# A change to a kernel

A Trainium2 kernel in raw Bass. Each change is traced through the code before it is run; then its result is given, and at the end why.

## The inputs

From the reference program:

~~~python
kernel_name = 'mk_xattn_ffn_d1_seqx_r4_129f37'
~~~

The reference program's inputs, by name, type and shape:

~~~text
x: float32 [4, 512, 512]
ctx_1024: float32 [4, 512, 256]
L0_xattn_Wq: float32 [128, 256]
L0_xattn_bq: float32 [128]
L0_xattn_Wk: float32 [128, 256]
L0_xattn_bk: float32 [128]
L0_ffn_gate_cp: float32 [8134]
L0_ffn_up_cp: float32 [8134]
L0_ffn_down_cp: float32 [8134]
~~~

## The kernel

This version passes the check below. Parts that the changes do not touch are left out, as marked.

~~~python
import numpy as np
import concourse.bass as bass
from concourse import mybir
from contextlib import ExitStack
BF16 = mybir.dt.np(mybir.dt.bfloat16)
B, TOK, HID, CTX, DK, INTER = 4, 512, 512, 256, 128, 2048
NCTRL = int(INTER * HID / 128.9)
STEP = (NCTRL - 1) / (INTER * HID - 1)
PERIOD = 1 / STEP
P = 128
NT = HID // P
CLS = 4
MT = INTER // P
G_NODES = 4 * CLS + 1
G_FN = 2 * G_NODES
G_K = 3 * G_FN
TAPS = 8
POWERS = 4
WROWS = TAPS * POWERS
D_EDGES = (0, 45, 73, 105, 138, 171, 202, 229, 266, 301, 327, 367, 399, 430, 458, 498, 526, 555, 593, 624, 655, 687,
           718, 744, 777, 813, 844, 875, 916, 942, 976, 1009, 1040, 1071, 1108, 1137, 1175, 1198, 1232, 1259, 1298,
           1327, 1364, 1391, 1430, 1460, 1489, 1519, 1552, 1585, 1617, 1649, 1684, 1719, 1753, 1785, 1814, 1848,
           1878, 1914, 1947, 1977, 2009, 2048)
D_CELLS = len(D_EDGES) - 1
D_NODES = len(D_EDGES)
D_LIVE = 64
D_FIRST = (68, None, 8, 38)
BLK = 48
SHIFT = 71
STRIP = CLS * BLK
ROOM = 256
PAIRS = MT // 2
RES = 2 * CLS + PAIRS
EARLY, FILL = 10, 3
HALF = 64
QUAD = 32
ORDER = [CLS * w + a for pair in ((1, 3), (0, 2)) for a in range(CLS) for w in pair]
GROUPS = (range(0, 8), range(8, 12), range(12, 16))
WIDTH = PERIOD / 4
S2, S3 = 256.0, 2048.0
EPS = 1e-5
def hermite(u):
    return 2 * u**3 - 3 * u**2 + 1, u**3 - 2 * u**2 + u, 3 * u**2 - 2 * u**3, u**3 - u**2
def basis_at(pos, nodes):
    c = np.clip(np.searchsorted(nodes, pos, side="right") - 1, 0, len(nodes) - 2)
    width = nodes[c + 1] - nodes[c]
    out = np.zeros((len(pos), 2 * len(nodes)))
    for k, h in enumerate(hermite((pos - nodes[c]) / width)):
        out[np.arange(len(pos)), 2 * c + k] = h * (width / WIDTH if k % 2 else 1)
    return out, c
TAP_VALUE = 0.5 * np.array([[0, -1, 2, -1], [2, 0, -5, 3], [0, 1, 4, -3], [0, 0, -1, 1]])
TAP_SLOPE = 0.5 * np.array([[-1, 4, -3, 0], [0, -10, 9, 0], [1, 8, -9, 0], [0, -2, 3, 0]]) * WIDTH * STEP
def node_taps(t):
    k = np.floor(t).astype(np.int64)
    f = (t - k)[..., None] ** np.arange(4)
    return control(k[..., None] + np.arange(-1, 3)), np.stack([f @ TAP_VALUE.T, f @ TAP_SLOPE.T], -2)
def control(k):
    return np.clip(k, 0, NCTRL - 1)
def cell_residual(pos, left, right, knot):
    inside = (knot > left) & (knot < right)
    knot = np.where(inside, knot, right)
    width = right - left
    _, _, value, slope = hermite((pos - left) / width)
    x, e = np.maximum(pos - knot, 0) * STEP, (right - knot) * STEP
    r2 = x**2 - (value * e**2 + slope * 2 * e * width * STEP)
    r3 = x**3 - (value * e**3 + slope * 3 * e**2 * width * STEP)
    return np.where(inside, r2, 0) * S2, np.where(inside, r3, 0) * S3
# ... lines 68 to 89 left out
def blocks(w):
    return D_FIRST[w] + np.arange(BLK) if D_FIRST[w] is not None else np.append(np.arange(BLK // 2), np.arange(P - BLK // 2, P))
def constants():
# ... lines 93 to 106 left out
    taps = np.stack([np.tile(control(knot[rows[a].ravel()] + np.arange(-2, TAPS - 2)[:, None]), (POWERS, 1)) for a in range(CLS)])
# ... lines 108 to 111 left out
    pick = np.zeros((CLS, POWERS, TAPS, 2, P))
# ... lines 113 to 123 left out
        mid, half = (phase.max() + phase.min()) / 2, (phase.max() - phase.min()) / 2
# ... lines 125 to 161 left out
    for m in range(MT):
# ... lines 163 to 166 left out
        basis[:, m] = np.concatenate([placed[:, QUAD * q:QUAD * (q + 1)] for q in (w, (w + 1) % CLS)], 1)
        if not np.isclose(basis[:, m].sum(), full.sum()):
            raise ValueError("a tile's cells outside its class")
        spread[k, m, np.arange(P)] = 0.5 / S2
# ... lines 171 to 177 left out
    c["d_spread"] = np.tile(spread.reshape(HALF, INTER), (2, 1)).astype(BF16)
    c["d_r2"], c["d_r3"] = (r.reshape(P, MT * STRIP).astype(np.float16) for r in (r2, r3))
    return c, at, hidden, tiles
def xattn_spline_ffn_kernel(nc: bass.Bass, d, out: bass.AP):
    f32, f32r, bf16, fp16 = mybir.dt.float32, mybir.dt.float32r, mybir.dt.bfloat16, mybir.dt.float16
    ALU, ACT, AX = mybir.AluOpType, mybir.ActivationFunctionType, mybir.AxisListType
    ctx = ExitStack()
    with ctx:
        def sb(name, shape, dt, stack=ctx):
            return stack.enter_context(nc.sbuf_tensor(name, shape, dt))
        def sem(name):
            return ctx.enter_context(nc.semaphore(name))
        wqk = sb("wqk", [P, 2, CTX // P, DK], f32)
        bqk = sb("bqk", [DK, 2], f32)
        masks = sb("masks", [P, P + 3 + G_K], f32)
        thrice, zp = sb("thrice", [P, G_K], f32r), sb("zp", [P, 2, TOK], f32r)
        ident, g_winlow, g_low = masks[:, 0:P], masks[:, P:P + 1], masks[0:G_K, P + 1:P + 3]
        g_basis = sb("g_basis", [P, CLS, QUAD], f32)
        neghalf = sb("neghalf", [P, NT], f32)
# ... lines 197 to 223 left out
        weighted = sb("weighted", [P, 2, HID], f32, prep)
        pick = sb("pick", [P, 2, P], bf16, prep)
        sb("pad", [P, MT * STRIP - 3 * HID - P], f32, prep)
        warm = sb("warm", [P, HID], bf16, prep)
# ... lines 228 to 234 left out
        sb("pad6", [P, 2 * HID], f32, prep)
        r2g, r3g = (sb(n, [P, INTER], fp16, prep) for n in ("r2g", "r3g"))
        knots = sb("knots", [P, 5, HID], f32, prep)
        spread = sb("spread", [P, MT, P], bf16, prep)
# ... lines 239 to 241 left out
        again = ExitStack()
        sb("pad2", [P, MT * ROOM + 2 * CLS * G_K + 4 * HID + INTER], f32, again)
        rd3 = sb("rd3", [P, MT * STRIP], fp16, again)
        rd2 = sb("rd2", [P, MT * STRIP], fp16, again)
# ... lines 246 to 255 left out
        def in_blocks(row, w):
            if D_FIRST[w] is None:
                return bass.AP(tensor=row.tensor, offset=row.offset,
                               ap=[list(row.ap[0]), [P, CLS], [P - BLK // 2, 2], [1, BLK // 2]])
            return row.rearrange("p (g n) -> p g n", g=CLS)[:, :, D_FIRST[w]:D_FIRST[w] + BLK]
        def pieces(dst, row, w):
            dst, row = (x.rearrange("p (g n) -> p g n", g=CLS) for x in (dst, row))
            if D_FIRST[w] is not None:
                return [(dst, row[:, :, D_FIRST[w]:D_FIRST[w] + BLK])]
            half = BLK // 2
            return [(dst[:, :, 0:half], row[:, :, 0:half]), (dst[:, :, half:BLK], row[:, :, P - half:P])]
        def in_tiles(psum):
            return psum[0:G_K, :].rearrange("p (w n) -> p w n", w=CLS)
        bank = [ctx.enter_context(nc.psum_tensor(f"bank{n}", [P, 512], f32)) for n in range(8)]
        gbank, ubank, obank = bank[0:2], bank[2:4], bank[0:4]
        zgbank, zdbank = bank[4], bank[5]
        basis_bank = (zgbank, zdbank)
        abank = bank[6:8]
        names = """wqk_in bqk_in ident_in basis_in ctx_in x_in xt_in gwin_in uwin_in pick_in power_in coef_in r_in rd_in dnode_in dbasis_in
            knot_in out_stored
            consts_set warm_set turn_set win_hi win_split power_done node_mm node_hi node_done
            jump_sums jump_k2 jump_c jump_d jump_hi jump_split res_mm res_mul res_done
            dtap_mul dtap_sum dv_hi dv_done
            qk_mm qk_done energy_mm max_done exp_done rinv_done prob_done pT_mm ph_done pl_done
            stats1 mv1_done ve1_done rstd1_done nmr_done xh_done xsplit_done xm_mm xm_scaled x1_added
            stats2 mv2_done ve2_done rstd2_done xn2_done xn2T_mm xn2t_copied xn2r_done
            x1_kept zp_mm zp_hi zp_done zg_mm zg_hi zg_done g_mm u_mm silu_done mult_done ih_done basis_mm odd_hi odd_done zd_hi zd_done
            out_mm out_added"""
        s = {n: sem(n) for n in names.split()}
        def first(b):
            return isinstance(b, int) and b == 0
        def attention_only(st):
            st.constants()
# ... lines 289 to 294 left out
            for r in range(2):
                st.residual(r)
            for t in range(3, 7):
                st.keep_warm(t)
            for r in range(2):
                st.spread(r)
            st.residual(2)
            st.keep_warm(7)
            st.residual(3)
            for t in range(8, 10):
                st.keep_warm(t)
# ... lines 306 to 309 left out
            for r in range(4, 6):
                st.residual(r)
            st.stats(0)
            st.spread(4)
# ... lines 314 to 321 left out
            for t in range(2):
                st.softmax(0, t)
            st.residual(6)
            for t in range(2):
                st.energy(0, t)
# ... lines 327 to 332 left out
            st.scale(0)
            st.residual(7)
            st.energy(0, 2)
            st.mean_shift(0)
# ... lines 337 to 343 left out
            for t in range(2):
                st.add_xm(0, t)
            st.residual(8)
            st.add_xm(0, 2)
            for r in range(9, 11):
                st.residual(r)
            st.spread(8)
            st.add_xm(0, 3)
            for r in range(11, 13):
                st.residual(r)
            for t in range(2):
                st.prob_t(0, t)
            st.spread(9)
            st.keep_warm(10)
            for t in range(2, 4):
                st.prob_t(0, t)
            for t in range(11, 13):
                st.keep_warm(t)
            st.cast_t(0, 0)
            st.residual(13)
            st.cast_t(0, 1)
            st.keep_warm(13)
            for t in range(3):
                st.xm(0, t)
            st.residual(14)
            st.xm(0, 3)
            st.residual(15)
            st.spread(10)
            st.keep_warm(14)
            st.spread(11)
            for t in range(15, 20):
                st.keep_warm(t)
            st.spread(12)
            st.norm_t(0, 0)
            st.cast_t(0, 2)
            st.norm_t(0, 1)
            st.spread(13)
            st.norm_t(0, 2)
            st.cast_t(0, 3)
            st.norm_t(0, 3)
            for r in range(14, 16):
                st.spread(r)
        def ffn(st, b, a=None):
            st.project(b)
            if a is not None:
                st.between(a)
            else:
                st.replicate(b)
            for m in range(4):
                st.activate(b, m)
            if a is not None:
                st.qk(a)
            for m in range(4):
                st.gate_up(b, m)
            for m in range(4):
                st.round_inter(b, m)
            for m in range(4, 8):
                st.activate(b, m)
                st.gate_up(b, m)
                st.round_inter(b, m)
            if a is not None:
                for t in range(2):
                    st.energy(a, t)
                    st.softmax(a, t)
            st.gate_up(b, 8)
            if a is not None:
                st.energy(a, 2)
                st.softmax(a, 2)
            st.gate_up(b, 9)
            if a is not None:
                st.energy(a, 3)
                st.softmax(a, 3)
            st.down_basis(b, 0)
            if a is not None:
                st.scale(a)
            for m in range(8, 10):
# ... lines 420 to 424 left out
            st.round_inter(b, 10)
            if a is not None:
                st.prob_t(a, 0)
            st.gate_up(b, 11)
            if a is not None:
                st.split_prob(a, 0)
            st.activate(b, 11)
            st.round_inter(b, 11)
            if a is not None:
                st.prob_t(a, 1)
            st.gate_up(b, 12)
            st.activate(b, 12)
            st.round_inter(b, 12)
            if a is not None:
                st.split_prob(a, 1)
            st.gate_up(b, 13)
            if a is not None:
                st.prob_t(a, 2)
            st.activate(b, 13)
            st.round_inter(b, 13)
            st.gate_up(b, 14)
            if a is not None:
                st.prob_t(a, 3)
                st.split_prob(a, 2)
# ... lines 449 to 452 left out
            st.round_inter(b, 15)
            if a is not None:
                st.split_prob(a, 3)
                st.split_x(a)
# ... lines 457 to 461 left out
            st.down(b, 1, range(0, 16))
            if a is not None:
                st.stats(a)
                for t in range(3):
# ... lines 466 to 468 left out
                    st.add_xm(a, t)
            st.down_split(b)
            if a is not None:
                for t in range(2, 4):
                    st.add_xm(a, t)
                st.xm(a, 3)
            st.down(b, 2, range(0, 16))
            for t in range(2):
                st.down_tail(b, t)
            st.down(b, 3, range(0, 16))
            if a is not None:
                st.cast_t(a, 0)
                st.norm_t(a, 0)
                for t in range(1, 3):
                    st.cast_t(a, t)
                st.norm_t(a, 1)
            st.down_tail(b, 2)
            if a is not None:
                for t in range(2, 4):
                    st.norm_t(a, t)
            st.down_tail(b, 3)
            if a is not None:
                st.cast_t(a, 3)
        def program(eng, st):
            attention_only(st)
            with eng.Fori(0, B - 1) as b:
                ffn(st, b, b + 1)
            ffn(st, B - 1)
        block = ctx.enter_context(nc.Block())
        @block.sync
        def _(sp):
            def load(dst, name, signal):
                sp.dma_start(dst, d[name]).then_inc(s[signal], 16)
            load(win[:, 0, HID // 2:HID], "g_win", "gwin_in")
            load(win[:, 0, 0:HID // 2], "g_node", "gwin_in")
            load(win[:, 1, 0:HID // 2], "u_node", "uwin_in")
            load(win[:, 1, HID // 2:HID], "u_win", "uwin_in")
            load(r3g[:], "g_r3", "r_in")
            load(masks[:], "ident", "ident_in")
            load(pick[:].rearrange("p k n -> p (k n)"), "g_pick", "pick_in")
            load(r2g[:], "g_r2", "r_in")
            load(power[:], "g_power", "power_in")
            load(wqk[:, 0], "wqT", "wqk_in")
            load(coef[:], "g_coef", "coef_in")
            load(wqk[:, 1], "wkT", "wqk_in")
            sp.dma_start(ctxT[:], d["ctxT"][0]).then_inc(s["ctx_in"], 16)
            load(bqk[:, 1:2], "bk", "bqk_in")
            load(bqk[:, 0:1], "bq", "bqk_in")
            sp.dma_start(x[:], d["x"][0]).then_inc(s["x_in"], 16)
            sp.dma_start(xT[:], d["xT"][0]).then_inc(s["xt_in"], 16)
            load(knots[:].rearrange("p w n -> p (w n)"), "d_knot", "knot_in")
            load(spread[:].rearrange("p m n -> p (m n)"), "d_spread", "knot_in")
            load(d_coef[:].rearrange("p k n -> p (k n)"), "d_coef", "dnode_in")
            load(g_basis[:].rearrange("p a n -> p (a n)"), "g_basis", "basis_in")
            load(d_u[:].rearrange("p m n -> p (m n)"), "d_basis", "dbasis_in")
            load(d_pt[:].rearrange("p k n -> p (k n)"), "d_node", "dnode_in")
            sp.wait_ge(s["res_mul"], 4 * CLS)
            load(rd2[:], "d_r2", "rd_in")
            load(rd3[:], "d_r3", "rd_in")
            def store(b, t):
                sp.wait_ge(s["out_added"], NT * b + t + 1)
                sp.dma_start(out[bass.ds(b, 1), t].rearrange("a p n -> (a p) n"), xres[:, t]).then_inc(s["out_stored"], 16)
            def fetch(src, b):
                return d[src][bass.ds(b, 1)].rearrange("a p t n -> (a p) t n")
            def batch(b, more):
                sp.wait_ge(s["xn2_done"], NT * (b + 1))
                sp.wait_ge(s["x1_kept"], b + 1)
                sp.dma_start(x[:], fetch("x", b + 1)).then_inc(s["x_in"], 16)
                sp.wait_ge(s["xn2T_mm"], NT * (b + 1))
                sp.dma_start(xT[:], fetch("xT", b + 1)).then_inc(s["xt_in"], 16)
                if more:
                    sp.wait_ge(s["qk_mm"], 2 * b + 4)
                    sp.dma_start(ctxT[:], fetch("ctxT", b + 2)).then_inc(s["ctx_in"], 16)
                for t in range(NT):
                    store(b, t)
            sp.wait_ge(s["qk_mm"], 2)
            sp.dma_start(ctxT[:], d["ctxT"][1]).then_inc(s["ctx_in"], 16)
            with sp.Fori(0, B - 2) as b:
                batch(b, True)
            batch(B - 2, False)
            for t in range(NT):
                store(B - 1, t)
            sp.wait_ge(s["out_stored"], 16 * NT * B + 1)
        @block.scalar
        def _(act):
            class Stages:
                def constants():
                    pass
                def keep_warm(i):
                    pass
                def split_windows(a):
                    act.wait_ge(s[("gwin_in", "uwin_in")[a]], 2 * 16)
                    nc.scalar.activation(win_h[:, a], win[:, a], ACT.Copy).then_inc(s["win_hi"], 1)
                def qk(b):
                    for n in range(2):
                        act.wait_ge(s["qk_mm"], 2 * b + n + 1)
                        if n == 0:
                            act.wait_ge(s["bqk_in"], 2 * 16)
                            if not (isinstance(b, int) and b == 0):
                                act.wait_ge(s["x1_added"], NT * b)
                        nc.scalar.activation(qk_[:, n], abank[n][:], ACT.Identity, bias=bqk[:, n:n + 1]).then_inc(s["qk_done"], 1)
                def stats(b):
                    pass
                def energy(b, t):
                    pass
                def softmax(b, t):
                    act.wait_ge(s["max_done"], NT * b + t + 1)
                    if t == 0 and not (isinstance(b, int) and b == 0):
                        act.wait_ge(s["zp_mm"], b)
                    nc.scalar.activation(prob[:, t], abank[t % 2][:], ACT.Exp, bias=nmax[:, t:t + 1],
                                         accum_out=rsum[:, t:t + 1]).then_inc(s["exp_done"], 1)
                def mean_shift(b):
                    pass
                def scale(b):
                    pass
                def spread(r):
                    pass
                def residual(r):
                    pass
                def prob_t(b, t):
                    pass
                def split_prob(b, t):
                    act.wait_ge(s["pT_mm"], NT * b + t + 1)
                    nc.scalar.activation(ph[:, t], abank[t % 2][:], ACT.Copy).then_inc(s["ph_done"], 1)
                def split_x(b):
                    act.wait_ge(s["xt_in"], 16 * (b + 1))
                    if not (isinstance(b, int) and b == 0):
                        act.wait_ge(s["u_mm"], MT * b)
                    nc.scalar.activation(xh[:], xT[:], ACT.Copy).then_inc(s["xh_done"], 1)
                def powers(a):
                    pass
                def node_weights(u):
                    n, a = u // CLS, u % CLS
                    act.wait_ge(s["node_mm"], u + 1)
                    nc.scalar.activation(gu_v[n][:, a:MT:CLS], in_tiles(bank[4 + u % 2]), ACT.Copy).then_inc(s["node_hi"], 1)
                def down_nodes():
                    act.wait_ge(s["dtap_sum"], 2)
                    nc.scalar.activation(d_v[:, 0], d_coef[:, 0], ACT.Copy).then_inc(s["dv_hi"], 1)
                def jump_inputs():
                    act.wait_ge(s["knot_in"], 32)
                    nc.scalar.activation(knots[:, 2], knots[:, 2], ACT.Copy, scale=0.75).then_inc(s["jump_k2"], 1)
                def jumps():
                    for k in range(2):
                        act.wait_ge(s["jump_d"], k + 1)
                        nc.scalar.activation(jump[k], (ja, jb)[k], ACT.Copy).then_inc(s["jump_hi"], 1)
                def turn():
                    act.wait_ge(s["ident_in"], 16)
                    nc.scalar.activation(turn_[:, QUAD:P], ident[:, 0:P - QUAD], ACT.Copy).then_inc(s["turn_set"], 1)
                    nc.scalar.activation(turn_[:, 0:QUAD], ident[:, P - QUAD:P], ACT.Copy).then_inc(s["turn_set"], 1)
                    nc.scalar.activation(thrice[:], masks[:, P + 3:], ACT.Copy).then_inc(s["turn_set"], 1)
                def xm(b, t):
                    pass
                def add_xm(b, t):
                    act.wait_ge(s["xm_mm"], NT * b + t + 1)
                    if t == 0:
                        act.wait_ge(s["nmr_done"], b + 1)
                    if t >= 2:
                        act.wait_ge(s["x1_added"], NT * b + t - 1)
                    nc.scalar.activation(xm_[:, t % 2], abank[t % 2][:], ACT.Identity, bias=nmr1[:, t:t + 1],
                                         scale=rstd1[:, t:t + 1]).then_inc(s["xm_scaled"], 1)
                def cast_t(b, t):
                    act.wait_ge(s["xn2T_mm"], NT * b + t + 1)
                    nc.scalar.activation(xn2T[:, t], abank[t % 2][:], ACT.Copy).then_inc(s["xn2t_copied"], 1)
                def norm_t(b, t):
                    pass
                def project(b):
                    act.wait_ge(s["zp_mm"], b + 1)
                    nc.scalar.activation(zp[:, 0], zgbank[:], ACT.Copy).then_inc(s["zp_hi"], 1)
                def between(b):
                    Stages.replicate(b - 1)
                def replicate(b):
                    act.wait_ge(s["zg_mm"], b + 1)
                    if isinstance(b, int) and b == 0 or not isinstance(b, int):
                        act.wait_ge(s["res_done"], RES)
                        act.wait_ge(s["dv_done"], 1)
                    nc.scalar.activation(zg[:], zgbank[0:G_K, :], ACT.Copy).then_inc(s["zg_hi"], 1)
                def gate_up(b, m):
                    pass
                def activate(b, m):
                    act.wait_ge(s["g_mm"], MT * b + m + 1)
                    nc.scalar.activation(inter[:, m], gbank[m % 2][:], ACT.Silu).then_inc(s["silu_done"], 1)
                def round_inter(b, m):
                    pass
                def down_basis(b, g):
                    pass
                def odd_split(b):
                    act.wait_ge(s["basis_mm"], len(GROUPS) * b + 1)
                    nc.scalar.activation(zd[:, 0], zgbank[:], ACT.Copy).then_inc(s["odd_hi"], 1)
                def odd_place(b):
                    pass
                def down_split(b):
                    act.wait_ge(s["basis_mm"], len(GROUPS) * (b + 1))
                    nc.scalar.activation(zd[:, 0], zdbank[:], ACT.Copy).then_inc(s["zd_hi"], 1)
                def down(b, t, tiles):
                    pass
                def down_tail(b, t):
                    pass
            qk_, xm_, turn_ = qk, xm, turn
            program(act, Stages)
        @block.vector
        def _(dve):
            V = nc.vector
            class Stages:
                def constants():
                    V.memset(warm[:], 1.0).then_inc(s["warm_set"], 1)
                    V.memset(eps[:], EPS)
                    V.memset(ones[:], 1.0).then_inc(s["out_stored"], 1)
                    V.memset(neghalf[:], -0.5).then_inc(s["consts_set"], 1)
                def keep_warm(i):
                    pass
                def split_windows(a):
                    if a == 0:
                        dve.wait_ge(s["ident_in"], 16)
                    dve.wait_ge(s["win_hi"], a + 1)
                    V.scalar_tensor_tensor(win_hl[:, a], win_h[:, a], g_winlow, win[:, a], ALU.mult, ALU.add).then_inc(s["win_split"], 1)
                def qk(b):
                    pass
                def stats(b):
                    dve.wait_ge(s["x_in"], 16 * (b + 1))
                    for t in range(NT):
                        last = V.bn_stats(bst1[:, t], x[:, t])
# ... lines 690 to 695 left out
                def mean_shift(b):
                    dve.wait_ge(s["rstd1_done"], b + 1)
                    V.scalar_tensor_tensor(nmr1[:], mv1[:, :, 0], -1.0, rstd1[:], ALU.mult, ALU.mult).then_inc(s["nmr_done"], 1)
                def energy(b, t):
                    pass
                def softmax(b, t):
                    dve.wait_ge(s["energy_mm"], NT * b + t + 1)
                    V.tensor_reduce(nmax[:, t:t + 1], abank[t % 2][:], AX.X, ALU.max, negate=True).then_inc(s["max_done"], 1)
                def scale(b):
                    dve.wait_ge(s["exp_done"], NT * (b + 1))
                    V.reciprocal(rinv[:], rsum[:]).then_inc(s["rinv_done"], 1)
                    dve.wait_ge(s["rinv_done"], b + 1)
                    for t in range(NT):
                        V.tensor_scalar(prob[:, t], prob[:, t], rinv[:, t:t + 1], None, ALU.mult).then_inc(s["prob_done"], 1)
                def spread(r):
                    pass
                def residual(r):
                    dve.wait_ge(s["res_mm"], r + 1)
                    if r == 0:
                        dve.wait_ge(s["r_in"], 32)
                    if r >= 2:
                        dve.wait_ge(s["res_done"], r - 1)
                    if r == 2 * CLS:
                        dve.wait_ge(s["rd_in"], 32)
                    n = r % CLS if r < 2 * CLS else r - 2 * CLS
                    for k, part in enumerate((r2g, r3g) if r < 2 * CLS else (rd2, rd3)):
                        width = HID if r < 2 * CLS else 2 * STRIP
                        V.tensor_tensor(prod2[:, r % 2, k, 0:width], bank[2 * (r % 2) + k][:, 0:width], part[:, n * width:(n + 1) * width], ALU.mult).then_inc(s["res_mul"], 1)
                def prob_t(b, t):
                    pass
                def split_prob(b, t):
                    dve.wait_ge(s["ph_done"], NT * b + t + 1)
                    V.tensor_tensor(pl[:, t], abank[t % 2][:], ph[:, t].bitcast(f32), ALU.subtract).then_inc(s["pl_done"], 1)
                def split_x(b):
                    dve.wait_ge(s["xh_done"], b + 1)
                    V.tensor_tensor(xl[:], xT[:], xh[:].bitcast(f32), ALU.subtract).then_inc(s["xsplit_done"], 1)
                def powers(a):
                    pass
                def node_weights(u):
                    n, a = u // CLS, u % CLS
                    dve.wait_ge(s["node_hi"], u + 1)
                    part = gu_v[n][:, a:MT:CLS]
                    V.scalar_tensor_tensor(part, part.bitcast(f32), g_low[:, 1:2], in_tiles(bank[4 + u % 2]), ALU.mult, ALU.add).then_inc(s["node_done"], 1)
                def down_nodes():
                    dve.wait_ge(s["dtap_mul"], 4)
                    V.tensor_tensor(d_coef[:, 0:2], d_coef[:, 0:2], d_coef[:, 2:4], ALU.add).then_inc(s["dtap_sum"], 1)
                    dve.wait_ge(s["dtap_sum"], 1)
                    V.tensor_tensor(d_coef[:, 0], d_coef[:, 0], d_coef[:, 1], ALU.add).then_inc(s["dtap_sum"], 1)
                    dve.wait_ge(s["dtap_sum"], 2)
                    dve.wait_ge(s["dv_hi"], 1)
                    V.tensor_tensor(d_v[:, 1], d_coef[:, 0], d_v[:, 0].bitcast(f32), ALU.subtract).then_inc(s["dv_done"], 1)
                def jump_inputs():
                    pass
# ... lines 749 to 759 left out
                def turn():
                    pass
                def xm(b, t):
                    pass
                def add_xm(b, t):
                    dve.wait_ge(s["xm_scaled"], NT * b + t + 1)
                    V.tensor_tensor(x[:, t], x[:, t], xm_[:, t % 2], ALU.add).then_inc(s["x1_added"], 1)
                    dve.wait_ge(s["x1_added"], NT * b + t + 1)
                    V.bn_stats(bst2[:, t], x[:, t]).then_inc(s["stats2"], 1)
                    dve.wait_ge(s["consts_set"], 1)
                    dve.wait_ge(s["stats2"], NT * b + t + 1)
                    V.bn_aggr(mv2[:, t], bst2[:, t]).then_inc(s["mv2_done"], 1)
                    if t:
                        normalise(b, t - 1)
                    if t == NT - 1:
                        normalise(b, t)
                def cast_t(b, t):
                    dve.wait_ge(s["xn2t_copied"], NT * b + t + 1)
                    V.tensor_copy(xn2r[:, t], xn2T[:, t]).then_inc(s["xn2r_done"], 1)
                def norm_t(b, t):
                    pass
                def project(b):
                    dve.wait_ge(s["zp_hi"], b + 1)
                    V.tensor_tensor(zp[:, 1], zgbank[:], zp[:, 0].bitcast(f32), ALU.subtract).then_inc(s["zp_done"], 1)
                def between(b):
                    Stages.replicate(b - 1)
                def replicate(b):
                    dve.wait_ge(s["zg_hi"], b + 1)
                    V.scalar_tensor_tensor(zg[:], zg[:].bitcast(f32), g_low[:, 0:1], zgbank[0:G_K, :], ALU.mult, ALU.add).then_inc(s["zg_done"], 1)
                def gate_up(b, m):
                    pass
                def activate(b, m):
                    dve.wait_ge(s["silu_done"], MT * b + m + 1)
                    dve.wait_ge(s["u_mm"], MT * b + m + 1)
                    V.tensor_tensor(inter[:, m], inter[:, m], ubank[m % 2][:], ALU.mult).then_inc(s["mult_done"], 1)
                def round_inter(b, m):
                    pass
                def down_basis(b, g):
                    pass
                def odd_split(b):
                    dve.wait_ge(s["odd_hi"], b + 1)
                    V.tensor_tensor(zd[:, 1], zgbank[:], zd[:, 0].bitcast(f32), ALU.subtract).then_inc(s["odd_done"], 1)
                def odd_place(b):
                    pass
                def down_split(b):
                    dve.wait_ge(s["zd_hi"], b + 1)
                    V.tensor_tensor(zd[:, 1], zdbank[:], zd[:, 0].bitcast(f32), ALU.subtract).then_inc(s["zd_done"], 1)
                def down(b, t, tiles):
                    pass
                def down_tail(b, t):
                    dve.wait_ge(s["out_mm"], NT * b + t + 1)
                    dve.wait_ge(s["x1_kept"], b + 1)
                    V.tensor_tensor(xres[:, t], xres[:, t], obank[t][:], ALU.add).then_inc(s["out_added"], 1)
            def normalise(b, t):
                dve.wait_ge(s["rstd2_done"], NT * b + t + 1)
                V.tensor_scalar(xn2[:, t], x[:, t], mv2[:, t, 0:1], rstd2[:, t:t + 1], ALU.subtract, ALU.mult).then_inc(s["xn2_done"], 1)
            xm_ = xm
            program(dve, Stages)
        @block.gpsimd
        def _(pool):
            G = nc.gpsimd
            class Stages:
                def constants():
                    pass
                def keep_warm(i):
                    pass
                def split_windows(a):
                    pass
                def qk(b):
                    pass
                def stats(b):
                    pool.wait_ge(s["consts_set"], 1)
                    pool.wait_ge(s["mv1_done"], b + 1)
                    G.tensor_tensor(ve1[:], mv1[:, :, 1], eps[:], ALU.add).then_inc(s["ve1_done"], 1)
                    pool.wait_ge(s["ve1_done"], b + 1)
                    G.tensor_tensor(rstd1[:], ve1[:], neghalf[:], ALU.pow).then_inc(s["rstd1_done"], 1)
                def energy(b, t):
                    pass
                def softmax(b, t):
                    pass
                def mean_shift(b):
                    pass
                def scale(b):
                    pass
                def spread(r):
                    pass
                def residual(r):
                    pool.wait_ge(s["res_mul"], 2 * r + 2)
                    if r < 2 * CLS:
                        dst = gu_r[r // CLS][:, r % CLS]
                    else:
                        if r == 2 * CLS:
                            pool.wait_ge(s["node_mm"], 2 * CLS)
                        dst = d_r[:, 2 * (r - 2 * CLS):2 * (r - 2 * CLS) + 2].rearrange("p m n -> p (m n)")
                    width = HID if r < 2 * CLS else 2 * STRIP
                    G.tensor_tensor(dst, prod2[:, r % 2, 0, 0:width], prod2[:, r % 2, 1, 0:width], ALU.add).then_inc(s["res_done"], 1)
                def prob_t(b, t):
                    pass
                def split_prob(b, t):
                    pass
                def split_x(b):
                    pass
                def powers(a):
                    pool.wait_ge(s[("gwin_in", "uwin_in")[a]], 2 * 16)
                    pool.wait_ge(s["power_in"], 16)
                    G.tensor_tensor(weighted[:, a], power[:], win[:, a], ALU.mult).then_inc(s["power_done"], 1)
                def node_weights(u):
                    pass
                def down_nodes():
                    pool.wait_ge(s["dnode_in"], 32)
                    for k in range(4):
                        G.tensor_tensor(d_coef[:, k], d_coef[:, k], d_pt[:, k], ALU.mult).then_inc(s["dtap_mul"], 1)
# ... lines 872 to 879 left out
                    G.tensor_tensor(knots[:, 1], knots[:, 1], knots[:, 3], ALU.add).then_inc(s["jump_sums"], 1)
                def jumps():
                    pass
                def turn():
                    pass
                def xm(b, t):
                    pass
                def add_xm(b, t):
                    pool.wait_ge(s["mv2_done"], NT * b + t + 1)
                    G.tensor_tensor(ve2[:, t:t + 1], mv2[:, t, 1:2], eps[:, t:t + 1], ALU.add).then_inc(s["ve2_done"], 1)
                    pool.wait_ge(s["ve2_done"], NT * b + t + 1)
                    G.tensor_tensor(rstd2[:, t:t + 1], ve2[:, t:t + 1], neghalf[:, t:t + 1], ALU.pow).then_inc(s["rstd2_done"], 1)
                def cast_t(b, t):
                    pass
                def norm_t(b, t):
                    pass
                def project(b):
                    pool.wait_ge(s["res_done"], RES)
                    pool.wait_ge(s["dv_done"], 1)
                    pool.wait_ge(s["x1_added"], NT * (b + 1))
                    pool.wait_ge(s["out_stored"], 16 * NT * b + 1)
                    G.tensor_tensor(xres[:], x[:], ones[:].broadcast_to([P, NT, HID]), ALU.mult).then_inc(s["x1_kept"], 1)
                def between(b):
                    pass
                def replicate(b):
                    pass
                def gate_up(b, m):
                    pass
                def activate(b, m):
                    pass
                def round_inter(b, m):
                    pool.wait_ge(s["mult_done"], MT * b + m + 1)
                    G.tensor_tensor(ih[:, m], inter[:, m], ones[:, 0].broadcast_to([P, TOK]), ALU.mult).then_inc(s["ih_done"], 1)
                def down_basis(b, g):
                    pass
                def odd_split(b):
                    pass
                def odd_place(b):
                    pass
                def down_split(b):
                    pass
                def down(b, t, tiles):
                    pass
                def down_tail(b, t):
                    pass
            program(pool, Stages)
        @block.tensor
        def _(pe):
            mm = nc.tensor.matmul
            class Stages:
                def constants():
                    pe.wait_ge(s["warm_set"], 1)
                def keep_warm(i):
                    if i == EARLY:
                        pe.wait_ge(s["node_done"], 2 * CLS)
                    for _ in range(FILL):
                        mm(zdbank[:], warm[:, 0:P], warm[:], start=True, stop=True)
                def split_windows(a):
                    pass
                def qk(b):
                    if not isinstance(b, int) or b != 0:
                        pe.wait_ge(s["ctx_in"], 16 * (b + 1))
                    else:
                        pe.wait_ge(s["ctx_in"], 16)
                        pe.wait_ge(s["wqk_in"], 2 * 16)
                    pe.wait_ge(s["xn2t_copied"], NT * b)
                    for n in range(2):
                        if n == 1 and not first(b):
                            Stages.replicate(b - 1)
                        for c in range(CTX // P):
                            last = mm(abank[n][:], wqk[:, n, c], ctxT[:, c], start=c == 0, stop=c == CTX // P - 1)
                        last.then_inc(s["qk_mm"], 1)
                def stats(b):
                    pass
                def energy(b, t):
                    if t == 0:
                        pe.wait_ge(s["qk_done"], 2 * b + 2)
                    if t >= 2:
                        pe.wait_ge(s["exp_done"], NT * b + t - 1)
                    mm(abank[t % 2][:], qk_[:, 0, t * P:(t + 1) * P], qk_[:, 1], start=True, stop=True).then_inc(s["energy_mm"], 1)
                def softmax(b, t):
                    pass
                def mean_shift(b):
                    pass
                def scale(b):
                    pass
                def residual(r):
                    pass
                def spread(r):
                    if r >= 2:
                        pe.wait_ge(s["res_mul"], 2 * (r - 1))
                    if r in (0, CLS):
                        pe.wait_ge(s["win_split"], r // CLS + 1)
                    if r == 0:
                        pe.wait_ge(s["pick_in"], 16)
                    if r == 2 * CLS:
                        pe.wait_ge(s["jump_split"], 2)
                    for k in range(2):
                        dst = bank[2 * (r % 2) + k]
                        if r < 2 * CLS:
                            c = slice(r % CLS * WROWS, (r % CLS + 1) * WROWS)
                            last = mm(dst[:], pick[c, k], win_hl[c, r // CLS], start=True, stop=True)
                        else:
                            for n in range(2):
                                m = 2 * (r - 2 * CLS) + n
                                for part, row in pieces(dst[:, n * STRIP:(n + 1) * STRIP], jump[k], m // CLS):
                                    last = mm(part, spread_[:, m], row, start=True, stop=True)
                    last.then_inc(s["res_mm"], 1)
                def prob_t(b, t):
                    if t == 0:
                        pe.wait_ge(s["ident_in"], 16)
                        pe.wait_ge(s["prob_done"], NT * (b + 1))
                    if t >= 2:
                        pe.wait_ge(s["pl_done"], NT * b + t - 1)
                    for m in range(NT):
                        last = nc.tensor.transpose(abank[t % 2][:, m * P:(m + 1) * P], prob[:, m, t * P:(t + 1) * P], ident)
                    last.then_inc(s["pT_mm"], 1)
                def split_prob(b, t):
                    pass
                def split_x(b):
                    pass
                def powers(a):
                    pass
                def node_weights(u):
                    n, a = u // CLS, u % CLS
                    if u == 0:
                        pe.wait_ge(s["coef_in"], 16)
                    if a == 0:
                        pe.wait_ge(s["power_done"], n + 1)
                    if u >= 2:
                        pe.wait_ge(s["node_done"], u - 1)
                    c = slice(a * WROWS, (a + 1) * WROWS)
                    mm(bank[4 + u % 2][0:G_K], coef[c], weighted[c, n], start=True, stop=True).then_inc(s["node_mm"], 1)
                def down_nodes():
                    pass
                def jump_inputs():
                    pass
                def jumps():
                    pass
                def turn():
                    pass
                def xm(b, t):
                    if t == 0:
                        pe.wait_ge(s["xsplit_done"], b + 1)
                        pe.wait_ge(s["pl_done"], NT * (b + 1))
                    if t >= 2:
                        pe.wait_ge(s["xm_scaled"], NT * b + t - 1)
                    c = slice(t * P, (t + 1) * P)
                    for n in range(NT):
                        mm(abank[t % 2][:], xh[:, n, c], ph[:, n], start=n == 0, stop=False)
                        mm(abank[t % 2][:], xh[:, n, c], pl[:, n], start=False, stop=False)
                        last = mm(abank[t % 2][:], xl[:, n, c], ph[:, n], start=False, stop=n == NT - 1)
                    last.then_inc(s["xm_mm"], 1)
                def add_xm(b, t):
                    pass
                def norm_t(b, t):
                    if t == 0:
                        pe.wait_ge(s["xn2_done"], NT * (b + 1))
                        pe.wait_ge(s["xm_scaled"], NT * (b + 1))
                    if t >= 2:
                        pe.wait_ge(s["xn2t_copied"], NT * b + t - 1)
                    for l in range(NT):
                        last = nc.tensor.transpose(abank[t % 2][:, l * P:(l + 1) * P], xn2[:, l, t * P:(t + 1) * P], ident)
                    last.then_inc(s["xn2T_mm"], 1)
                def cast_t(b, t):
                    pass
                def project(b):
                    pe.wait_ge(s["xn2t_copied"], NT * (b + 1))
                    pe.wait_ge(s["node_done"], 2 * CLS)
                    pe.wait_ge(s["basis_in"], 16)
                    for a in range(CLS):
                        last = mm(zgbank[a * QUAD:(a + 1) * QUAD], g_basis[:, a], xn2T[:, a], start=True, stop=True, skip_group_check=True)
                    last.then_inc(s["zp_mm"], 1)
                def between(b):
                    pass
                def replicate(b):
                    pe.wait_ge(s["turn_set"], 3)
                    pe.wait_ge(s["zp_done"], b + 1)
                    for z in range(2):
                        last = mm(zgbank[0:G_K, :], thrice[:], zp[:, z], start=z == 0, stop=z == 1)
                    last.then_inc(s["zg_mm"], 1)
                def gate_up(b, m):
                    i = ORDER[m]
                    w, a = i // CLS, i % CLS
                    if m == 0:
                        pe.wait_ge(s["zg_done"], b + 1)
                        pe.wait_ge(s["xn2r_done"], NT * (b + 1))
                        pe.wait_ge(s["res_done"], RES)
                        pe.wait_ge(s["dv_done"], 1)
                    for n, (dst, read, done) in enumerate(((gbank, "silu_done", "g_mm"), (ubank, "mult_done", "u_mm"))):
                        if m >= 2:
                            pe.wait_ge(s[read], MT * b + m - 1)
                        mm(dst[m % 2][:], gu_r[n][:, a, w * P:(w + 1) * P], xn2r[:, a], start=True, stop=False)
                        mm(dst[m % 2][:], gu_v[n][:, i], zg[:], start=False, stop=True).then_inc(s[done], 1)
                def activate(b, m):
                    pass
                def round_inter(b, m):
                    pass
                def down_basis(b, g):
                    if g == 0:
                        pe.wait_ge(s["dbasis_in"], 16)
                    if g == 1:
                        pe.wait_ge(s["zd_done"], b)
                    pe.wait_ge(s["mult_done"], MT * b + GROUPS[g][-1] + 1)
                    dst = basis_bank[g > 0]
                    for m in GROUPS[g]:
                        half = slice(m % 2 * HALF, (m % 2 + 1) * HALF)
                        last = mm(dst[half], d_u[:, ORDER[m]], inter[:, m], start=m % (MT // 2) < 2, stop=m % (MT // 2) >= MT // 2 - 2, skip_group_check=True)
                    last.then_inc(s["basis_mm"], 1)
                def odd_split(b):
                    pass
                def odd_place(b):
                    pe.wait_ge(s["turn_set"], 2)
                    pe.wait_ge(s["odd_done"], b + 1)
                    for z in range(2):
                        mm(zdbank[:], turn_[:], zd[:, z], start=False, stop=False, skip_group_check=True)
                def down_split(b):
                    pass
                def down(b, t, tiles):
                    if t == 0:
                        if tiles[0] == 0:
                            pe.wait_ge(s["silu_done"], MT * b + MT - 1)
                        pe.wait_ge(s["ih_done"], MT * b + tiles[-1] + 1)
                    if t == 1:
                        pe.wait_ge(s["mult_done"], MT * (b + 1))
                    for m in tiles:
                        i = ORDER[m]
                        mm(in_blocks(obank[t][:], i // CLS), ih[:, m, t * P:(t + 1) * P], d_r[:, i], start=m == 0, stop=False, skip_group_check=True)
                def down_tail(b, t):
                    if t == 0:
                        pe.wait_ge(s["zd_done"], b + 1)
                    for z, v in ((0, 0), (0, 1), (1, 0)):
                        last = mm(obank[t][:], zd[:, z, t * P:(t + 1) * P], d_v[:, v], start=False, stop=(z, v) == (1, 0), skip_group_check=True)
                    last.then_inc(s["out_mm"], 1)
            qk_, spread_, turn_ = qk, spread, turn
            program(pe, Stages)
def kernel(x, ctx_1024, L0_xattn_Wq, L0_xattn_bq, L0_xattn_Wk, L0_xattn_bk, L0_ffn_gate_cp, L0_ffn_up_cp, L0_ffn_down_cp):
    import concourse.bacc as bacc
# ... lines 1118 to 1122 left out
    def tiled(a):
        return a.reshape(*a.shape[:-2], -1, P, a.shape[-1]).swapaxes(-3, -2)
# ... lines 1125 to 1132 left out
    d = {k[3:]: nc.dram_tensor(k, v.shape, mybir.dt.from_np(v.dtype), kind="ExternalInput").ap() for k, v in arrays.items()}
    out = nc.dram_tensor("out", (B, NT, P, HID), mybir.dt.float32, kind="ExternalOutput").ap()
# ... lines 1135 to 1139 left out
~~~

## The check

Each version is built for the chip and then run in the instruction-level simulator with its race detector on. The run must end, and the outputs must be finite and agree with the reference within bounds. A version can fail by a data race, a semaphore race, a deadlock, NaN or inf, wrong values, a read of memory that it has not written, or a refusal by the build. The simulator fills memory that was never written with NaN and refuses most reads of bytes that still belong to an earlier tile. The race detector takes semaphore waits and drains, with what follows from them, as order. Queue order serves between TensorE's matmuls and transposes, except in the row-tile case below; on another engine it does not order a compute instruction's write after an earlier compute instruction's read, whatever the distance. It also counts as data races, when nothing orders them, two engines on one PSUM bank and 32-partition quadrant, reads included; two matmuls from different row tiles of one tiling mode into one bank and quadrant; and two Pool instructions in which different Q7 cores both read or both write the same 16 partitions, the cores being counted from each operand's start partition. A wait on an engine's compute instruction covers its earlier compute instructions. Most reads of SBUF or PSUM bytes last written under another tensor's name are refused, padding included.

## Change 1, to the kernel above

~~~diff
--- before.py
+++ after.py
@@ -271,7 +271,7 @@
         zgbank, zdbank = bank[4], bank[5]
         basis_bank = (zgbank, zdbank)
         abank = bank[6:8]
-        names = """wqk_in bqk_in ident_in basis_in ctx_in x_in xt_in gwin_in uwin_in pick_in power_in coef_in r_in rd_in dnode_in dbasis_in
+        names = """wqk_in bqk_in ident_in basis_in ctx_in x_in xt_in gwin_in uwin_in pick_in power_in coef_in r_in r_rest_in rd_in dnode_in dbasis_in
             knot_in out_stored
             consts_set warm_set turn_set win_hi win_split power_done node_mm node_hi node_done
             jump_sums jump_k2 jump_c jump_d jump_hi jump_split res_mm res_mul res_done
@@ -360,14 +360,15 @@
             for t in range(11, 13):
                 st.keep_warm(t)
             st.cast_t(0, 0)
+            st.round_t(0, 0)
             st.residual(13)
             st.cast_t(0, 1)
+            st.round_t(0, 1)
             st.keep_warm(13)
             for t in range(3):
                 st.xm(0, t)
             st.residual(14)
             st.xm(0, 3)
-            st.residual(15)
             st.spread(10)
             st.keep_warm(14)
             st.spread(11)
@@ -383,8 +384,11 @@
             st.norm_t(0, 3)
             for r in range(14, 16):
                 st.spread(r)
+            st.project(0)
+            for t in range(2, 4):
+                st.round_t(0, t)
+            st.residual(15)
         def ffn(st, b, a=None):
-            st.project(b)
             if a is not None:
                 st.between(a)
             else:
@@ -478,9 +482,11 @@
             st.down(b, 3, range(0, 16))
             if a is not None:
                 st.cast_t(a, 0)
+                st.round_t(a, 0)
                 st.norm_t(a, 0)
                 for t in range(1, 3):
                     st.cast_t(a, t)
+                    st.round_t(a, t)
                 st.norm_t(a, 1)
             st.down_tail(b, 2)
             if a is not None:
@@ -489,6 +495,8 @@
             st.down_tail(b, 3)
             if a is not None:
                 st.cast_t(a, 3)
+                st.round_t(a, 3)
+                st.project(a)
         def program(eng, st):
             attention_only(st)
             with eng.Fori(0, B - 1) as b:
@@ -501,12 +509,13 @@
                 sp.dma_start(dst, d[name]).then_inc(s[signal], 16)
             load(win[:, 0, HID // 2:HID], "g_win", "gwin_in")
             load(win[:, 0, 0:HID // 2], "g_node", "gwin_in")
+            load(masks[:], "ident", "ident_in")
+            load(pick[:].rearrange("p k n -> p (k n)"), "g_pick", "pick_in")
             load(win[:, 1, 0:HID // 2], "u_node", "uwin_in")
             load(win[:, 1, HID // 2:HID], "u_win", "uwin_in")
-            load(r3g[:], "g_r3", "r_in")
-            load(masks[:], "ident", "ident_in")
-            load(pick[:].rearrange("p k n -> p (k n)"), "g_pick", "pick_in")
-            load(r2g[:], "g_r2", "r_in")
+            for half, signal in ((slice(0, INTER // 2), "r_in"), (slice(INTER // 2, INTER), "r_rest_in")):
+                for table, name in ((r2g, "g_r2"), (r3g, "g_r3")):
+                    sp.dma_start(table[:, half], d[name][:, half]).then_inc(s[signal], 16)
             load(power[:], "g_power", "power_in")
             load(wqk[:, 0], "wqT", "wqk_in")
             load(coef[:], "g_coef", "coef_in")
@@ -626,6 +635,8 @@
                         act.wait_ge(s["x1_added"], NT * b + t - 1)
                     nc.scalar.activation(xm_[:, t % 2], abank[t % 2][:], ACT.Identity, bias=nmr1[:, t:t + 1],
                                          scale=rstd1[:, t:t + 1]).then_inc(s["xm_scaled"], 1)
+                def round_t(b, t):
+                    pass
                 def cast_t(b, t):
                     act.wait_ge(s["xn2T_mm"], NT * b + t + 1)
                     nc.scalar.activation(xn2T[:, t], abank[t % 2][:], ACT.Copy).then_inc(s["xn2t_copied"], 1)
@@ -638,9 +649,6 @@
                     Stages.replicate(b - 1)
                 def replicate(b):
                     act.wait_ge(s["zg_mm"], b + 1)
-                    if isinstance(b, int) and b == 0 or not isinstance(b, int):
-                        act.wait_ge(s["res_done"], RES)
-                        act.wait_ge(s["dv_done"], 1)
                     nc.scalar.activation(zg[:], zgbank[0:G_K, :], ACT.Copy).then_inc(s["zg_hi"], 1)
                 def gate_up(b, m):
                     pass
@@ -711,8 +719,8 @@
                     pass
                 def residual(r):
                     dve.wait_ge(s["res_mm"], r + 1)
-                    if r == 0:
-                        dve.wait_ge(s["r_in"], 32)
+                    if r in (0, 2):
+                        dve.wait_ge(s[("r_in", "r_rest_in")[r // 2]], 32)
                     if r >= 2:
                         dve.wait_ge(s["res_done"], r - 1)
                     if r == 2 * CLS:
@@ -774,6 +782,8 @@
                     if t == NT - 1:
                         normalise(b, t)
                 def cast_t(b, t):
+                    pass
+                def round_t(b, t):
                     dve.wait_ge(s["xn2t_copied"], NT * b + t + 1)
                     V.tensor_copy(xn2r[:, t], xn2T[:, t]).then_inc(s["xn2r_done"], 1)
                 def norm_t(b, t):
@@ -889,20 +899,22 @@
                     G.tensor_tensor(ve2[:, t:t + 1], mv2[:, t, 1:2], eps[:, t:t + 1], ALU.add).then_inc(s["ve2_done"], 1)
                     pool.wait_ge(s["ve2_done"], NT * b + t + 1)
                     G.tensor_tensor(rstd2[:, t:t + 1], ve2[:, t:t + 1], neghalf[:, t:t + 1], ALU.pow).then_inc(s["rstd2_done"], 1)
+                def round_t(b, t):
+                    pass
                 def cast_t(b, t):
                     pass
                 def norm_t(b, t):
                     pass
                 def project(b):
+                    pass
+                def between(b):
+                    Stages.replicate(b - 1)
+                def replicate(b):
                     pool.wait_ge(s["res_done"], RES)
                     pool.wait_ge(s["dv_done"], 1)
                     pool.wait_ge(s["x1_added"], NT * (b + 1))
                     pool.wait_ge(s["out_stored"], 16 * NT * b + 1)
                     G.tensor_tensor(xres[:], x[:], ones[:].broadcast_to([P, NT, HID]), ALU.mult).then_inc(s["x1_kept"], 1)
-                def between(b):
-                    pass
-                def replicate(b):
-                    pass
                 def gate_up(b, m):
                     pass
                 def activate(b, m):
@@ -1041,6 +1053,8 @@
                     for l in range(NT):
                         last = nc.tensor.transpose(abank[t % 2][:, l * P:(l + 1) * P], xn2[:, l, t * P:(t + 1) * P], ident)
                     last.then_inc(s["xn2T_mm"], 1)
+                def round_t(b, t):
+                    pass
                 def cast_t(b, t):
                     pass
                 def project(b):
@@ -1063,8 +1077,10 @@
                     w, a = i // CLS, i % CLS
                     if m == 0:
                         pe.wait_ge(s["zg_done"], b + 1)
-                        pe.wait_ge(s["xn2r_done"], NT * (b + 1))
-                        pe.wait_ge(s["res_done"], RES)
+                        pe.wait_ge(s["res_mul"], 2 * RES)
+                        pe.wait_ge(s["res_done"], 2 * CLS)
+                    if m in (0, 2, 4, 6):
+                        pe.wait_ge(s["xn2r_done"], NT * b + a + 1)
                         pe.wait_ge(s["dv_done"], 1)
                     for n, (dst, read, done) in enumerate(((gbank, "silu_done", "g_mm"), (ubank, "mult_done", "u_mm"))):
                         if m >= 2:
~~~

### Trace

1. The diff, hunk by hunk.
 - Names: a semaphore `r_rest_in` is added.
 - `attention_only`: `round_t(0, t)` follows `cast_t(0, 0)` and `cast_t(0, 1)`. `residual(15)` leaves its place before `spread(10)`. The tail becomes `project(0)`, `round_t(0, 2..3)`, `residual(15)`.
 - `ffn`: `project(b)` leaves the head. `round_t(a, t)` follows each `cast_t(a, t)`, and `project(a)` ends the body.
 - Sync: `masks` and `pick` load earlier, and r2g/r3g load in column halves.
 - Act: an empty `round_t`; `replicate` loses its waits on `res_done` and `dv_done`.
 - DVE: `residual` waits at r = 0 and 2; the xn2r copy moves from `cast_t` to `round_t`.
 - Pool: the xres copy moves from `project` to `replicate`, reached also through `between`; an empty `round_t`.
 - PE: an empty `round_t`; `gate_up` waits on `res_mul` and on a partial `res_done`, with `xn2r_done` and `dv_done` at m = 0, 2, 4, 6.

2. Methods. `round_t` appears in all four `Stages` classes, so each engine can run `program`. Only DVE has a body; its former `cast_t` is now `pass`, so each t still produces one `xn2r_done`.

3. Table loads. The first pair, columns 0:1024 of r2g and r3g, raises `r_in` to 32; the second pair raises `r_rest_in` to 32. `residual(0)` reads 0:512 and `residual(1)` 512:1024, both after `r_in` 32. `residual(2)` reads 1024:1536 and waits on `("r_in", "r_rest_in")[1]`, 32. r = 3 to 7 follow on the same queue, the last four rereading columns already waited for. The DMA page of the Trainium skill says only the full increment shows that data has landed; 32 is the full count of both transfers on each name, so no partial count passes. Are the later `rd2`/`rd3` loads ordered after the second halves? `sp.wait_ge(s["res_mul"], 4 * CLS)` is 16, reached by `residual(7)`, behind the `r_rest_in` wait. Closed. The moved `masks` and `pick` loads keep their consumers' waits.

4. Can the new DVE tail deadlock? DVE runs `round_t(0,0)`, `residual(13)`, `round_t(0,1)`, `residual(14)`, `project(0)`, `round_t(0,2)`, `round_t(0,3)`, `residual(15)`.
 - `residual(13)` needs `res_mm` 14. PE `spread(13)` needs `res_mul` 24, from `residual(11)`, earlier on DVE.
 - PE passes `norm_t(0,2)` on `xn2t_copied` 1 and `norm_t(0,3)` on 2, both from Act alone.
 - `spread(14)` needs `res_mul` 26 and `spread(15)` needs 28, the latter from `residual(13)`.
 - PE `project(0)` needs `xn2t_copied` 4, again Act alone. Act then gives `zp_hi` 1 and DVE gives `zp_done` 1.
 - `residual(15)` needs `res_mm` 16, given before PE `project(0)`, and `res_done` 14, from Pool `residual(13)`.
 Nothing here waits on something later on its own queue.

5. PSUM around the late `residual(15)`. It reads banks 2 and 3. Meanwhile PE writes bank 4 in `project` and `replicate`, and banks 6 and 7 in `qk`. The first write to bank 2 is `gate_up(b, 0)` into `ubank[0]`, behind `pe.wait_ge(s["res_mul"], 2 * RES)`. RES = 8 + 8 = 16, so the wait is 32: two increments for each of r = 0..15. Bank 0, read by `residual(14)`, is covered too.

6. Partial waits in `gate_up`. ORDER gives (w, a) = (1,0), (3,0), (1,1), (3,1), (1,2), (3,2), (1,3), (3,3) for m = 0..7. At m = 0, 2, 4, 6, a is 0, 1, 2, 3 and the wait is `NT * b + a + 1`, ending at 4b+4. m = 1 reuses a = 0. From m = 8 all four slices are already waited for. DVE raises the count in order t, so each value names one slice. `gu_r` comes from Pool `residual(0..7)`, for which `res_done` 8 suffices.

7. Who now orders d_r for `down`? Full `res_done` is gone from PE. `down` at t == 0 waits `ih_done`, raised by Pool `round_inter`, which follows Pool `residual(15)` and a `res_done` wait in `replicate`. A wait on an engine's compute instruction covers its earlier compute instructions, so d_r is complete.

8. Project at the loop's end. Before the loop, `project(0)` makes `zp_mm` 1. Iterations b = 0, 1, 2 run `project(1)`, `(2)`, `(3)`, and the last `ffn` runs none: four in all, each `replicate(b)` finding `zp_done` b+1. For b = 1: PE `project(2)` follows `norm_t(2, 3)` and `down_tail(1, 3)`, and waits `xn2t_copied` 12. Act `cast_t(2,3)` precedes Act `project(2)`; DVE `round_t(2,3)` precedes DVE `project(2)`. No cycle.
 Bank 4 was last read in `odd_split`; PE passed `odd_done` in `odd_place`. Overwriting zp needs PE's earlier `replicate` finished, which `zp_mm`, later on PE, covers. Act `softmax(a, 0)` still waits `zp_mm` ≥ a, meaning `project(a-1)`, as before.

9. xn2T and xn2r reuse. DVE `round_t(a, t)` overwrites xn2r[:, t], read by PE `gate_up(b)`. It waits on `xn2t_copied`, which follows `xn2T_mm` from a later PE transpose, so the reads are over. Act's write of xn2T for batch a waits on transposes that need `xn2_done` NT*(a+1), raised by DVE after its `round_t(b, *)`. Ordered in both directions.

10. Pool xres. `between(a)` calls `replicate(a - 1)`, that is batch b, at the head of the loop; the last batch calls `replicate(3)` directly. Every wait moved along: `res_done`, `dv_done`, `x1_added` 4(b+1), `out_stored` 64b+1. At b = 1 that is 65, the four stores of batch 0 plus the memset's one. Sync still gets `x1_kept` b+1 before refilling x. Pool's order of real instructions is essentially unchanged.

11. Act's removed waits are the sensitive part. Does zg, or Act's later inter, occupy bytes of the preparation tensors? Act `replicate(0)` runs after `zg_mm`, hence after `zp_done` from DVE `project(0)`, which follows `residual(0..14)` on DVE. Not covered there: `residual(15)` reading rd2/rd3, and Pool's sums over prod2. inter is written after `g_mm`, behind `res_mul` 32 and `dv_done`, so rd2, rd3 and the node tables are finished. Pool's last read of prod2 is not behind that wait, so the change is sound only if zg avoids rd2/rd3/prod2 and inter avoids prod2.
 The allocations of zg, inter, prod2 and xn2r are left out, so no overlap can be shown. zp is printed: it is allocated in `ctx` ahead of the printed `prep` tensors, so its early write is not seen to touch them.

12. xn2r slices 2 and 3 are now written before `residual(15)` reads rd2/rd3. Slices 0 and 1 were already written before `residual(13)` and later ones read those tables, so an overlap would have to be partial; the layout is unseen and shows none. `xres`, the large overlay candidate, keeps `res_done` RES.

13. Weighing. No cycle, count error or PSUM overlap appears in the printed lines. The only exposure is a data race from byte sharing by zg or inter in unseen allocations, or a stale-tile read by `residual(15)`. The riskiest new access is the gate matmul into banks 0 and 2 with inter after it, closed for the tables by `pe.wait_ge(s["res_mul"], 2 * RES)`. The forecast is a pass, with a race as the main alternative.

Verdict before the run: it passes the check (chance of passing: 75 in 100).

### Result

The version passed the check. It also gave the right result on a Trainium2 chip.

## Why change 1 passed

A near version failed with a semaphore race:

~~~text
SemaphoreRace: DVE (I-457) waits for semaphore $112 r_in >= 32, which can be met by SP (I-58) (incremented it to 16), SP (I-59) (incremented it to 32) and also by SP (I-60) (incremented it to 48), SP (I-61) (incremented it to 64): on hardware the wait may pass after either.
~~~

From that version to this one (the hunks that bear on the fault; 4 others are left out):

~~~diff
--- before.py
+++ after.py
@@ -272,5 +272,5 @@
         basis_bank = (zgbank, zdbank)
         abank = bank[6:8]
-        names = """wqk_in bqk_in ident_in basis_in ctx_in x_in xt_in gwin_in uwin_in pick_in power_in coef_in r_in rd_in dnode_in dbasis_in
+        names = """wqk_in bqk_in ident_in basis_in ctx_in x_in xt_in gwin_in uwin_in pick_in power_in coef_in r_in r_rest_in rd_in dnode_in dbasis_in
             knot_in out_stored
             consts_set warm_set turn_set win_hi win_split power_done node_mm node_hi node_done
@@ -514,7 +514,7 @@
             load(win[:, 1, 0:HID // 2], "u_node", "uwin_in")
             load(win[:, 1, HID // 2:HID], "u_win", "uwin_in")
-            for half in (slice(0, INTER // 2), slice(INTER // 2, INTER)):
+            for half, signal in ((slice(0, INTER // 2), "r_in"), (slice(INTER // 2, INTER), "r_rest_in")):
                 for table, name in ((r2g, "g_r2"), (r3g, "g_r3")):
-                    sp.dma_start(table[:, half], d[name][:, half]).then_inc(s["r_in"], 16)
+                    sp.dma_start(table[:, half], d[name][:, half]).then_inc(s[signal], 16)
             load(power[:], "g_power", "power_in")
             load(wqk[:, 0], "wqT", "wqk_in")
@@ -724,5 +721,5 @@
                     dve.wait_ge(s["res_mm"], r + 1)
                     if r in (0, 2):
-                        dve.wait_ge(s["r_in"], 16 * (r + 2))
+                        dve.wait_ge(s[("r_in", "r_rest_in")[r // 2]], 32)
                     if r >= 2:
                         dve.wait_ge(s["res_done"], r - 1)
~~~

The easiest place to break is the split load of r2g and r3g. Four transfers now bring what two brought, and DVE starts on columns 0:512 before columns 1024:2048 need be there. Each half pair has its own semaphore, through `((slice(0, INTER // 2), "r_in"), (slice(INTER // 2, INTER), "r_rest_in"))`, and DVE waits with `s[("r_in", "r_rest_in")[r // 2]], 32`. Two transfers of 16 make 32, so each wait passes only when both transfers on its name are complete.

The near version sent all four to `s["r_in"]` and waited `16 * (r + 2)`: 32 at r = 0, 64 at r = 2. Its message names that first wait: `r_in >= 32` can be met by I-58 and I-59, or with increments of I-60 and I-61. The 64 wait needs all four and is not named.

The rule is in the message and in the Trainium skill's DMA page: transfers finish independently on up to 16 engines, and early completions of a later DMA can fill an earlier one's count. So the shared semaphore could also let stale table bytes be read on a chip; no chip run of the near version is shown.

The kernel before the change had one pair on `r_in` and one wait for 32, the full count. The changed version passed the simulator and gave the right result on a chip.

The trace in hindsight. The forecast was right. Step 3 decided it: two transfers of 16 per name, one wait of 32 on each, so no partial count can pass. Step 12 is false where it says "Slices 0 and 1 were already written before `residual(13)`": in the earlier kernel only `cast_t(0, 0)` stands before it, and `cast_t(0, 1)` follows `residual(13)` and precedes `residual(14)`. Steps 11 and 12 left open whether zg, inter or xn2r shares bytes with prod2, rd2 or rd3, since the allocations of zg, inter, prod2 and xn2r are left out; the pass shows that the simulator found no unordered or stale access there. Step 8 leans on `odd_place`, whose call is left out of the print.

To carry over. When a load is split so that a consumer can start on its first part, check that each part waited for separately has its own semaphore and that the wait asks for that semaphore's full count, or that the increments which the wait does not count are ordered after the wait or after those it counts; without that order, a threshold below the total on one shared semaphore does not say which DMA landed.
